# Smoothing, gated retention and an expert-choice feed-forward layer with top-k gather

A Trainium2 kernel in raw Bass, and a series of changes to it. Each change is traced through the code, then its result is given.

The first block smooths the input, then runs gated retention over 16 items in a software pipeline: each `step` handles the item before, its own item and the item after across the five engines, with two slots for most buffers. Counting semaphores order every engine against the others and, where a buffer is reused, an engine against itself. The second block finds a threshold per expert in 16 counting rounds, builds each expert's list of 1024 token rows with one-hot matmuls, gathers those rows by indirect DMA, applies two matmuls with Gelu, and scatter-adds the weighted result into the output. Experts alternate between two slots, while `block_hot`, `weight` and `y_sum` exist once and are guarded by waits on counts.

## The inputs

The reference program's inputs, by name, type and shape:

~~~text
x: float32 [16, 32, 750]
L0_tok_W_ve: float32 [128, 32]
L0_tok_b_ve: float32 [128]
L0_tok_W_lin: float32 [128, 128]
L0_tok_b_lin: float32 [128]
L0_attn_wq: float32 [128, 128]
L0_attn_bq: float32 [128]
L0_attn_wk: float32 [128, 128]
L0_attn_bk: float32 [128]
L0_attn_wv: float32 [128, 128]
L0_attn_bv: float32 [128]
L0_attn_wg: float32 [128, 128]
L0_attn_bg: float32 [128]
L0_ffn_Wr: float32 [128, 8]
L0_ffn_W1: float32 [8, 128, 512]
L0_ffn_b1: float32 [8, 512]
L0_ffn_W2: float32 [8, 512, 128]
L0_ffn_b2: float32 [8, 128]
~~~

## The kernel

This version passes the check below. Parts that the changes do not touch are left out, as marked.

~~~python
from contextlib import ExitStack
import numpy as np
import concourse.bass as bass
from concourse import mybir
F32 = mybir.dt.float32
BF16 = mybir.dt.bfloat16
I32 = mybir.dt.int32
U32 = mybir.dt.uint32
ALU = mybir.AluOpType
ACT = mybir.ActivationFunctionType
AX_X = mybir.AxisListType.X
B, CH, T, D = 16, 32, 750, 128
H, DH = 8, 16
C = 125
NC = T // C
HALF = NC // 2
N = B * T
E, F, CAP = 8, 512, 1024
FT = F // 128
G = CAP // 128
TILES = N // C
ROW = D + E
ALPHA = 0.1
EPS = 1e-5
ROUNDS = 16
class Item:
    def __init__(self, no, pair, slot):
        self.no, self.pair, self.slot = no, pair, slot
def item(no):
    return Item(no, no // 2, no % 2)
UNITS = ["h0", "h1", "x0", "x1", "q0", "q1", "k0", "k1", "t0", "t1", "v0", "v1", "v2", "s0", "s1", "b0", "b1", "lg"]
FRONT = UNITS[:15]
def bank_of(unit):
    return UNITS.index(unit) % 3
def item_of(step, unit):
    return step + 1 if unit in FRONT else step - 1
def before_in_bank(step, unit):
    at, found = UNITS.index(unit), []
    while True:
# ... lines 40 to 46 left out
        if not absent:
            found.append((former, item_of(step, former)))
            if former in FRONT:
                return found
def early(it, n):
    return isinstance(it.no, int) and it.no < n
CONSTS = {}
def constants():
    p = np.arange(128)
    head = p // DH
    gamma = 1.0 - 2.0 ** (-5.0 - head.astype(np.float64))
    i = np.arange(C)
    parts = {
        "ident": np.eye(128),
        "keep": (p[:, None] >= i[None, :]),
        "q_decay": gamma[:, None] ** (-i[None, :]) / np.sqrt(DH),
        "k_decay": gamma[:, None] ** i[None, :],
        "chunk_decay": gamma[:, None] ** C,
        "odd_head": (head[:, None] % 2 == 1),
        "block_decay": (head[:, None] == head[None, :]) * gamma[:, None] ** C,
        "same_expert": (p[:, None] % E == p[None, :] % E),
        "earlier_row": (p[:, None] % E == p[None, :] % E) & (p[:, None] // E < p[None, :] // E),
        "expert_of": (p[:, None] % E == np.arange(E)[None, :]),
        "ones": np.ones((128, 128)),
        "steps": np.broadcast_to(0.25 ** np.arange(1, ROUNDS + 2)[None, :], (128, ROUNDS + 1)),
        "k_of": np.broadcast_to(np.arange(1, 4)[None, :], (128, 3)),
        "bound": np.broadcast_to(np.array([N - CAP, N - CAP, N - 2 * CAP])[None, :], (128, 3)),
        "partition": p[:, None],
        "half": np.full((128, NC), -0.5),
    }
    at = 0
    cols = []
    for name, a in parts.items():
        CONSTS[name] = (at, a.shape[1])
        at += a.shape[1]
        cols.append(a.astype(np.float32))
    return np.ascontiguousarray(np.concatenate(cols, axis=1))
def constants16():
    import ml_dtypes
    slot = np.arange(128)
    block = np.arange(G)
    tile = np.array([[b * NC + c for b in range(B)] for c in range(NC)]).reshape(-1)
    row = np.concatenate([slot, block, tile])
    return np.ascontiguousarray(np.broadcast_to(row[None, :], (128, row.size)).astype(ml_dtypes.bfloat16))
def program(nc, x, w_ve, b_ve, w_lin, b_lin, wq, bq, wk, bk, wv, bv, wg, bg, wr, w1, b1, w2, b2,
            consts, consts16, out):
    constants()
    smooth_dram = nc.dram_tensor("smooth_dram", (B, CH, T), F32).ap()
    rows_dram = nc.dram_tensor("rows_dram", (N, ROW), F32).ap()
# ... lines 96 to 100 left out
    with ExitStack() as ctx:
        def sb(name, shape, dt=F32):
            return ctx.enter_context(nc.sbuf_tensor(name, shape, dt))
        def psum(name, shape, dt=F32):
            return ctx.enter_context(nc.psum_tensor(name, shape, dt))
        def sem(name):
            return ctx.enter_context(nc.semaphore(name))
        cst = sb("cst", [128, consts.shape[1]])
        cst16 = sb("cst16", [128, consts16.shape[1]], BF16)
        def const(name, rows=128):
            at, n = CONSTS[name]
            return cst[0:rows, at:at + n]
# ... lines 113 to 126 left out
        def s1(name, shape, dt=F32):
            return stage1.enter_context(nc.sbuf_tensor(name, shape, dt))
# ... lines 129 to 158 left out
        def p1(name, shape):
            return stage1.enter_context(nc.psum_tensor(name, shape, F32))
# ... lines 161 to 200 left out
        def chunk(c):
            return slice(c * C, (c + 1) * C)
        def items_of_loop(i, odd):
            if odd:
                return Item(i * 2 + 1, i, 1), Item(i * 2 + 2, i + 1, 0), Item(i * 2 + 3, i + 1, 1)
            return Item(i * 2, i, 0), Item(i * 2 + 1, i, 1), Item(i * 2 + 2, i + 1, 0)
        def all_steps(eng, step):
            step(None, None, item(0))
            step(None, item(0), item(1))
            with eng.Fori(0, (B - 2) // 2) as i:
                for odd in range(2):
                    step(*items_of_loop(i, odd))
            step(item(B - 2), item(B - 1), None)
            step(item(B - 1), None, None)
        def step_no(before, own, after):
            return own.no if own else (after.no - 1 if after else before.no + 1)
        @block.sync
        def _(sp):
            sp.dma_start(cst[:, :], consts).then_inc(consts_in, 16)
            for k, (dst, src) in enumerate([
                    (weight_in[:, 4, :], w_lin), (ve_in[:, :], w_ve), (bve_in[:, :], b_ve.unsqueeze(1)),
                    (blin_in[:, :], b_lin.unsqueeze(0)),
                    (weight_in[:, 0, :], wq), (weight_in[:, 1, :], wk), (weight_in[:, 2, :], wv),
                    (weight_in[:, 3, :], wg), (w_col[:, 0:1], bq.unsqueeze(1)), (w_col[:, 1:2], bk.unsqueeze(1)),
                    (v_bias[:, :], bv.unsqueeze(0).broadcast_to([C, D])),
                    (g_bias[:, :], bg.unsqueeze(0).broadcast_to([C, D])),
                    (wr_sb[:, :], wr), (cst16[:, :], consts16)]):
                sp.dma_start(dst, src).then_inc(consts_in, 16)
            for j in range(4):
                sp.wait_ge(smooth_done, j + 1)
                sp.dma_start(smooth_rows[j * 128:(j + 1) * 128, :], smooth[:, j, :]).then_inc(smooth_out, 16)
            sp.wait_ge(smooth_out, 64)
            def step(before, own, after):
                if after:
                    if not early(after, 2):
                        sp.wait_ge(filled["h1"], after.no - 1)
                    sp.dma_start(s_in[after.slot][0:CH, :],
                                 smooth_dram[bass.ds(after.no, 1)].rearrange("a c t -> (a c) t")
                                 ).then_inc(s_loaded[after.slot], 16)
                if before:
                    sp.wait_ge(h2_done, before.no + 1)
                    sp.dma_start(out_items[bass.ds(before.no, 1)].rearrange("a p c d -> (a p) c d"),
                                 h2_sb[before.slot][:, :, :]).then_inc(h2_out[before.slot], 16)
                    sp.wait_ge(xn2_done, before.no + 1)
                    sp.wait_ge(logits_done, before.no + 1)
                    sp.dma_start(row_items[bass.ds(before.no, 1)].rearrange("a p c d -> (a p) c d"),
                                 row_sb[before.slot][:, :, :]).then_inc(rows_out[before.slot], 16)
            all_steps(sp, step)
            for k in range(2):
                sp.wait_ge(h2_out[k], 16 * B // 2)
                sp.wait_ge(rows_out[k], 16 * B // 2)
        @block.tensor
        def _(pe):
            pe.wait_ge(consts_in, 16 * 15)
            pe.transpose(bank[0][:, 0:D], weight_in[:, 4, :], ident).then_inc(setup_pe, 1)
            for k in range(4):
# ... lines 257 to 265 left out
            def claim(step, unit):
                for former, no in before_in_bank(step, unit):
                    pe.wait_ge(read[former], no + 1)
                return bank[bank_of(unit)]
            def scores(own, c):
                done = own.no * NC + (NC - 1 - c)
                if c == NC - 1:
                    pe.wait_ge(read["q1"], own.no + 1)
                    pe.wait_ge(q_odd_done, own.no + 1)
                    pe.wait_ge(read["k1"], own.no + 1)
                for h in range(H):
# ... lines 277 to 289 left out
            def values(own, c):
# ... lines 291 to 298 left out
                pe.wait_ge(low_masked, done + 1)
                pe.wait_ge(high_masked, done + 1)
                for h in range(H):
                    cols = slice(h * DH, (h + 1) * DH)
# ... lines 303 to 317 left out
                def x_units():
                    pe.wait_ge(xn_done, after.no + 1)
                    for k in range(2):
                        ps = claim(n, f"x{k}")
                        for c in range(HALF):
                            m = pe.transpose(ps[:, chunk(c)], xn[:, k * HALF + c, :], ident[0:C, 0:C])
                        m.then_inc(filled[f"x{k}"], 1)
                def project(name, w):
                    for k in range(2):
                        ps = claim(n, f"{name}{k}")
                        pe.wait_ge(read[f"x{k}"], after.no + 1)
                        pe.matmul(ps[:, 0:HALF * C], wT[:, w, :], xT[after.slot][:, k * HALF * C:(k + 1) * HALF * C],
                                  start=True, stop=True).then_inc(filled[f"{name}{k}"], 1)
# ... lines 331 to 338 left out
                def vg_units():
                    for k in range(3):
                        ps = claim(n, f"v{k}")
                        for c in range(2):
                            m = pe.matmul(ps[0:C, c * 2 * D:(c + 1) * 2 * D], xT[after.slot][:, chunk(2 * k + c)],
                                          wT[:, 2:4, :], start=True, stop=True)
                        m.then_inc(filled[f"v{k}"], 1)
# ... lines 346 to 402 left out
        def _(act):
# ... lines 404 to 413 left out
            def step(before, own, after):
                n = step_no(before, own, after)
                def copy_out(it, unit, dst, rows, cols):
                    act.wait_ge(filled[unit], it.no + 1)
                    act.copy(dst, bank[bank_of(unit)][0:rows, 0:cols]).then_inc(read[unit], 1)
                def high_scores(c):
                    done = own.no * NC + (NC - 1 - c)
                    act.wait_ge(high_scored, done + 1)
                    if not (isinstance(done, int) and done < 2):
                        act.wait_ge(out_done, done - 1)
                    act.copy(prob[c % 2][:, H // 2:H, :].rearrange("p (g e) i -> p g (e i)", e=2),
                             ps_score[0:C, 2:4, 0:2 * C]).then_inc(high_copied, 1)
                if own:
                    high_scores(5)
                if after:
                    if not early(after, 2):
                        act.wait_ge(h2_done, after.no - 1)
                    for k in range(2):
                        copy_out(after, f"h{k}", h_sb[after.slot][:, k * HALF:(k + 1) * HALF, :].rearrange("p c d -> p (c d)"),
                                 C, HALF * D)
                if own:
                    high_scores(4)
                    high_scores(3)
                if after:
                    if not early(after, 2):
                        act.wait_ge(filled["v2"], after.no - 1)
                    for k in range(2):
                        copy_out(after, f"x{k}", xT[after.slot][:, k * HALF * C:(k + 1) * HALF * C], D, HALF * C)
                if own:
                    high_scores(2)
                    high_scores(1)
                if after:
                    if not early(after, 2):
                        act.wait_ge(out_done, after.no * NC - NC)
                    for k in range(2):
                        copy_out(after, f"t{k}", k_tok[after.slot][:, k * HALF:(k + 1) * HALF, :].rearrange("p c d -> p (c d)"),
                                 C, HALF * D)
                if own:
                    high_scores(0)
                if after:
                    act.wait_ge(read["v2"], after.no + 1)
                    if not early(after, 2):
                        act.wait_ge(gated, after.no * NC - NC)
                    act.activation(gate[after.slot][:, :, :], gate_in[:, :, :], ACT.Silu).then_inc(gate_done, 1)
                if before:
                    for k in range(2):
                        if k == 0 and not early(before, 1):
                            act.wait_ge(filled["lg"], before.no)
                        copy_out(before, f"b{k}", x2T[:, k * HALF * C:(k + 1) * HALF * C], D, HALF * C)
            all_steps(act, step)
        @block.gpsimd
        def _(pool):
            pool.memset(s_in[0][CH:CH + 1, :], 1.0)
            pool.memset(s_in[1][CH:CH + 1, :], 1.0).then_inc(ones_set, 1)
            pool.wait_ge(consts_in, 16 * 15)
            def step(before, own, after):
                def high_mask(c):
                    done = own.no * NC + (NC - 1 - c)
                    pool.wait_ge(high_copied, done + 1)
                    p = prob[c % 2][:, H // 2:H, :]
                    pool.tensor_tensor(p, p, const("keep", C).unsqueeze(1).broadcast_to([C, H // 2, C]),
                                       ALU.mult).then_inc(high_masked, 1)
                def inverse_root(moments_ready, done, m, r):
                    pool.wait_ge(moments_ready, done)
                    return pool.tensor_tensor(r[:, :], m[:, :, 1], const("half", C), ALU.pow)
                if own:
                    high_mask(5)
                if before:
                    pool.wait_ge(gated, before.no * NC + NC)
                    if not early(before, 2):
                        pool.wait_ge(h2_out[before.slot], before.pair * 16)
                        pool.wait_ge(rows_out[before.slot], before.pair * 16)
                    pool.tensor_tensor(h2_sb[before.slot][:, :, :], h_sb[before.slot][:, :, :], attn[:, :, :],
                                       ALU.add).then_inc(h2_done, 1)
                if after:
                    inverse_root(moments_step, 2 * after.no + 2, moments, rstd).then_inc(rstd_done, 1)
                if own:
                    high_mask(4)
                    high_mask(3)
                if before:
                    inverse_root(moments2_step, 2 * before.no + 2, moments2, rstd2).then_inc(rstd2_done, 1)
                if own:
                    high_mask(2)
                if after:
                    pool.wait_ge(read["q0"], after.no + 1)
                    pool.wait_ge(read["q1"], after.no + 1)
                    pool.tensor_tensor(q_odd[after.slot][:, :], q_dec[after.slot][:, :],
                                       const("odd_head").broadcast_to([D, T]), ALU.mult).then_inc(q_odd_done, 1)
                if own:
                    high_mask(1)
                    high_mask(0)
            all_steps(pool, step)
        @block.vector
        def _(dve):
            dve.memset(keep9[:, :], 1.0 - ALPHA)
            dve.memset(diff[:, 0:1], 0.0).then_inc(scan_step, 1)
            for j in range(4):
                dve.wait_ge(x_in[j], 16)
                if j:
                    dve.wait_ge(smooth_done, j)
# ... lines 514 to 524 left out
                dve.tensor_tensor(smooth[:, j, :], fwd[:, :], bwd[:, :], ALU.add).then_inc(smooth_done, 1)
            dve.wait_ge(consts_in, 16 * 15)
            def step(before, own, after):
                n = step_no(before, own, after)
                def low_scores(c):
                    done = own.no * NC + (NC - 1 - c)
                    dve.wait_ge(low_scored, done + 1)
                    if not (isinstance(done, int) and done < 2):
                        dve.wait_ge(out_done, done - 1)
                    keep = const("keep", C).unsqueeze(1).unsqueeze(1).broadcast_to([C, 2, 2, C])
                    dve.tensor_tensor(prob[c % 2][:, 0:H // 2, :].rearrange("p (g e) i -> p g e i", e=2),
                                      ps_score[0:C, 0:2, 0:2 * C].rearrange("p g (e i) -> p g e i", e=2),
                                      keep, ALU.mult).then_inc(low_masked, 1)
                def states():
                    st = state[after.slot]
                    for k, (lo, hi) in enumerate(((1, NC - 1), (0, 1))):
                        dve.wait_ge(filled[f"s{k}"], after.no + 1)
                        dve.tensor_tensor(st[:, lo:hi, :],
                                          bank[bank_of(f"s{k}")][:, 0:(hi - lo) * D].rearrange("p (c d) -> p c d", d=D),
                                          const("block_decay").unsqueeze(1).broadcast_to([D, hi - lo, D]),
                                          ALU.mult).then_inc(read[f"s{k}"], 1)
                    dve.wait_ge(read["s1"], after.no + 1)
                    for k, c in enumerate(range(NC - 3, -1, -1)):
                        if k:
                            dve.wait_ge(state_step, after.no * (NC - 3) + k)
                        i = dve.scalar_tensor_tensor(st[:, c, :], st[:, c + 1, :], const("chunk_decay"), st[:, c, :],
                                                     ALU.mult, ALU.add)
                        i.then_inc(state_done if c == 0 else state_step, 1)
                def gated_out(c):
                    done = own.no * NC + (NC - 1 - c)
                    if c == NC - 1:
                        dve.wait_ge(gate_done, own.no + 1)
                        if not early(own, 1):
                            dve.wait_ge(h2_done, own.no)
                    dve.wait_ge(out_done, done + 1)
                    dve.tensor_tensor(attn[:, c, :], ps_out[0:C, 0:D],
                                      gate[own.slot][:, c, :], ALU.mult).then_inc(gated, 1)
                def norm_stats(src, st, st_done, mo, mo_step, no):
                    for c in range(NC):
                        i = dve.bn_stats(st[:, c, :], src[:, c, :])
                    i.then_inc(st_done, 1)
                    dve.wait_ge(consts_in, 16 * 15)
                    dve.wait_ge(st_done, no + 1)
                    for c in range(NC):
                        i = dve.bn_aggr(mo[:, c, :], st[:, c, :])
                    i.then_inc(mo_step, 1)
                    dve.wait_ge(mo_step, 2 * no + 1)
                    dve.tensor_scalar(mo[:, :, 1], mo[:, :, 1], EPS, None, ALU.add).then_inc(mo_step, 1)
                def normalise(dst, src, mo, r, r_done, done, no):
                    dve.wait_ge(r_done, no + 1)
                    for c in range(NC):
                        i = dve.tensor_scalar(dst[:, c, 0:D], src[:, c, :], mo[:, c, 0:1], r[:, c:c + 1],
                                              ALU.subtract, ALU.mult)
                    i.then_inc(done, 1)
                def projected(unit, k, dst, bias, decay):
# ... lines 580 to 582 left out
                    dve.scalar_tensor_tensor(
                        dst[:, cols].rearrange("p (c i) -> p c i", i=C),
                        bank[b][:, 0:HALF * C].rearrange("p (c i) -> p c i", i=C), bias,
                        decay.unsqueeze(1).broadcast_to([128, HALF, C]), ALU.add, ALU.mult).then_inc(read[unit], 1)
                if own:
                    low_scores(5)
# ... lines 589 to 597 left out
                if after:
                    if not early(after, 1):
                        dve.wait_ge(filled["x1"], after.no)
                    normalise(xn, h_sb[after.slot], moments, rstd, rstd_done, xn_done, after.no)
# ... lines 602 to 607 left out
                if before:
                    if not early(before, 2):
                        dve.wait_ge(rows_out[before.slot], before.pair * 16)
                    normalise(row_sb[before.slot], h2_sb[before.slot], moments2, rstd2, rstd2_done, xn2_done,
                              before.no)
                if after:
                    if not early(after, 2):
                        dve.wait_ge(out_done, after.no * NC - NC)
                    for k in range(2):
# ... lines 617 to 622 left out
                if after:
                    if not early(after, 1):
                        dve.wait_ge(gate_done, after.no)
                    for k in range(3):
# ... lines 627 to 631 left out
                        dve.tensor_tensor(gate_in[:, 2 * k:2 * k + 2, :], ps[:, :, 1, :],
                                          g_bias[:, :].unsqueeze(1).broadcast_to([C, 2, D]), ALU.add).then_inc(read[f"v{k}"], 1)
                if own:
                    low_scores(0)
# ... lines 636 to 647 left out
        def s2(name, shape, dt=F32):
            return ctx.enter_context(nc.sbuf_tensor(name, shape, dt))
# ... lines 650 to 670 left out
        row_counts = s2("row_counts", [128, 2])
        offsets = s2("offsets", [128, 3])
        sure_rank = s2("sure_rank", [128, T])
        band_rank = s2("band_rank", [128, T])
        place = s2("place", [128, T])
        place_tok = s2("place_tok", [C, E, TILES], I32)
        place_int = s2("place_int", [C, E, TILES], I32)
        block16 = s2("block16", [C, E, TILES], BF16)
        slot16 = s2("slot16", [C, E, TILES], BF16)
        slot_hot = [s2(f"slot_hot{k}", [C, TILES, 128], BF16) for k in range(2)]
        block_hot = s2("block_hot", [C, TILES, G], BF16)
        block_val = [s2(f"block_val{k}", [C, TILES, 2 * G], BF16) for k in range(2)]
        carrier = s2("carrier", [1, 1])
        idx_tile = s2("idx_tile", [128, G])
        idx = [s2(f"idx{k}", [128, G], U32) for k in range(2)]
        taken = [s2(f"taken{k}", [128, G, ROW]) for k in range(2)]
        takenT = s2("takenT", [D, CAP])
        hidden = s2("hidden", [128, FT, CAP])
        weight_exp = s2("weight_exp", [128, G])
        weight = s2("weight", [128, G])
        y_sum = s2("y_sum", [128, G, D])
        y = [s2(f"y{k}", [128, G, D]) for k in range(2)]
        w1_sb = [s2(f"w1_sb{k}", [D, F]) for k in range(2)]
        w2_sb = [s2(f"w2_sb{k}", [128, FT, D]) for k in range(2)]
        b1_sb = [s2(f"b1_sb{k}", [128, FT]) for k in range(2)]
        b2_sb = [s2(f"b2_sb{k}", [128, D]) for k in range(2)]
        banks = [psum(f"bank2_{k}", [128, 512]) for k in range(8)]
# ... lines 698 to 710 left out
        counted_act = sem("counted_act")
        totals_done = sem("totals_done")
        round_step = sem("round_step")
        rows_counted = sem("rows_counted")
        offsets_done = sem("offsets_done")
        place_done = sem("place_done")
        place_turned = sem("place_turned")
        split_step = sem("split_step")
        hot_step = sem("hot_step")
        hot_done = sem("hot_done")
        idx_ps = sem("idx_ps")
        idx_step = sem("idx_step")
        carried = sem("carried")
        idx_done = sem("idx_done")
        taken_in = [sem(f"taken_in{k}") for k in range(2)]
        taken_turned = sem("taken_turned")
        takenT_done = sem("takenT_done")
        hidden_ps = sem("hidden_ps")
        hidden_done = sem("hidden_done")
        weight_step = sem("weight_step")
        weight_done = sem("weight_done")
        y_ps = sem("y_ps")
        y_step = sem("y_step")
        y_done = sem("y_done")
        added = [sem(f"added{k}") for k in range(2)]
        weights_in = [sem(f"weights_in{k}") for k in range(2)]
        block = ctx.enter_context(nc.Block())
        def all_experts(eng, step):
            with eng.Fori(0, E // 2 - 1) as i:
                step(Item(i * 2, i, 0), False)
                step(Item(i * 2 + 1, i, 1), False)
            step(item(E - 2), True)
            step(item(E - 1), True)
        @block.sync
        def _(sp):
            def load(it):
                if not early(it, 2):
                    sp.wait_ge(y_done, 2 * (it.no - 1))
                for dst, src in ((w1_sb, w1), (w2_sb, w2), (b1_sb, b1), (b2_sb, b2)):
                    a = src[bass.ds(it.no, 1)]
                    if src is w1:
                        a = a.rearrange("a d f -> (a d) f")
                    elif src is w2:
                        a = a.rearrange("a (p t) d -> (a p) t d", t=FT)
                    elif src is b1:
                        a = a.rearrange("a (p t) -> (a p) t", t=FT)
                    else:
                        a = a.broadcast_to([128, D])
                    sp.dma_start(dst[it.slot][tuple(slice(None) for _ in a.shape)], a).then_inc(weights_in[it.slot], 16)
            load(item(0))
            load(item(1))
            with sp.Fori(1, E // 2) as i:
                load(Item(i * 2, i, 0))
                load(Item(i * 2 + 1, i, 1))
        @block.tensor
        def _(pe):
# ... lines 767 to 777 left out
            pe.wait_ge(exp_sums_done, 1)
            pe.matmul(banks[4][:, 0:E], const("ones"), exp_sums[:, :], start=True, stop=True).then_inc(sums_spread, 1)
            with pe.Fori(0, ROUNDS) as r:
                pe.wait_ge(counted_dve, r * 2 + 2)
# ... lines 782 to 793 left out
            def index(it):
                pe.wait_ge(hot_done, it.no + 1)
                pe.wait_ge(idx_done, it.no)
                for t in range(TILES):
                    m = pe.matmul(ps_idx[:, 0:2 * G], slot_hot[it.slot][:, t, :], block_val[it.slot][:, t, :],
                                  start=(t == 0), stop=(t == TILES - 1))
                m.then_inc(idx_ps, 1)
            pe.wait_ge(split_step, 2)
            index(item(0))
            def step(it, last):
                if not (last and it.slot == 1):
                    index(Item(it.no + 1, it.pair + it.slot, 1 - it.slot))
                pe.wait_ge(taken_in[it.slot], it.pair * 128 + 128)
                for k in range(2):
                    pe.wait_ge(takenT_done, it.no * 2)
                    for g in range(4):
                        m = pe.transpose(ps_T[k][:, g * 128:(g + 1) * 128], taken[it.slot][:, 4 * k + g, 0:D], ident)
                    m.then_inc(taken_turned, 1)
                pe.wait_ge(weights_in[it.slot], it.pair * 64 + 64)
                u = 0
                for k in range(2):
                    pe.wait_ge(takenT_done, it.no * 2 + k + 1)
                    for f in range(FT):
                        if u < 3:
                            pe.wait_ge(hidden_done, it.no * 8)
                        else:
                            pe.wait_ge(hidden_done, it.no * 8 + u - 2)
                        pe.matmul(ps_H[u % 3][:, :], w1_sb[it.slot][:, f * 128:(f + 1) * 128],
                                  takenT[:, k * 512:(k + 1) * 512], start=True, stop=True).then_inc(hidden_ps, 1)
                        u += 1
                for g in range(G):
                    if g % 4 == 0:
                        pe.wait_ge(hidden_done, it.no * 8 + 4 + g)
                        pe.wait_ge(y_done, it.no * 2)
                    for f in range(FT):
                        m = pe.matmul(ps_Y[g // 4][:, (g % 4) * D:(g % 4 + 1) * D],
                                      hidden[:, f, g * 128:(g + 1) * 128], w2_sb[it.slot][:, f, :],
                                      start=(f == 0), stop=(f == FT - 1), skip_group_check=True)
                    if g % 4 == 3:
                        m.then_inc(y_ps, 1)
            all_experts(pe, step)
        @block.scalar
        def _(act):
            act.wait_ge(top_done, 1)
            act.activation(scratch_act[:, :], lg_rows[:, :], ACT.Exp, bias=neg_top[:, 0:1],
                           accum_out=exp_sum[:, :]).then_inc(exp_done, 1)
            act.wait_ge(exp_done, 1)
            with act.Fori(0, ROUNDS) as r:
                act.wait_ge(thresholds_set, r + 1)
                act.activation(scratch_act[:, :], lg_rows[:, :], ACT.Sign, bias=thresholds[:, 2:3], scale=-1.0,
                               accum_out=counts[:, 2:3]).then_inc(counted_act, 1)
                act.wait_ge(counted_act, r + 1)
            def step(it, last):
                act.wait_ge(taken_in[it.slot], it.pair * 128 + 128)
                act.wait_ge(weight_done, it.no)
                act.activation(weight_exp[:, :], taken[it.slot][:, :, bass.ds(it.no + D, 1)].rearrange("p g a -> p (g a)"),
                               ACT.Exp, bias=neg_top[:, bass.ds(it.no + 1, 1)]).then_inc(weight_step, 1)
                for k in range(2):
                    act.wait_ge(taken_turned, it.no * 2 + k + 1)
                    act.wait_ge(hidden_ps, it.no * 8)
                    act.copy(takenT[:, k * 512:(k + 1) * 512], ps_T[k][:, :]).then_inc(takenT_done, 1)
                act.wait_ge(weights_in[it.slot], it.pair * 64 + 64)
                act.wait_ge(y_ps, it.no * 2)
                for u in range(2 * FT):
                    act.wait_ge(hidden_ps, it.no * 8 + u + 1)
                    k, f = u // FT, u % FT
                    act.activation(hidden[:, f, k * 512:(k + 1) * 512], ps_H[u % 3][:, :], ACT.Gelu,
                                   bias=b1_sb[it.slot][:, f:f + 1]).then_inc(hidden_done, 1)
            all_experts(act, step)
        @block.gpsimd
        def _(pool):
            last_token = pool.to_reg(N - 1)
            def carry_waits(count):
                pool.wait_ge(carried, count)
                pool.tensor_tensor(carrier[:, :], const("ones")[0:1, 0:1], const("ones")[0:1, 0:1],
                                   ALU.mult).then_inc(carried, 1)
            def take(it):
                pool.wait_ge(idx_done, it.no + 1)
                if not early(it, 2):
                    pool.wait_ge(taken_turned, it.no * 2 - 2)
                    pool.wait_ge(weight_step, it.no - 1)
                carry_waits(0 if early(it, 1) else it.no * 3 - 2)
                for g in range(G):
                    pool.indirect_dma_start(
                        out=taken[it.slot][:, g, :], out_offset=None, in_=rows_dram[:, :],
                        in_offset=bass.IndirectOffsetOnAxis(ap=idx[it.slot][:, g:g + 1], axis=0),
                        bounds_check=last_token, oob_is_err=False).then_inc(taken_in[it.slot], 16)
            take(item(0))
            def step(it, last):
                if not (last and it.slot == 1):
                    after = Item(it.no + 1, it.pair + it.slot, 1 - it.slot)
                    take(item(1) if isinstance(it.no, int) and it.no == 0 else after)
                for k in range(2):
                    pool.wait_ge(y_done, it.no * 2 + k + 1)
                    if k == 0:
                        pool.wait_ge(added[1 - it.slot], (it.pair + it.slot) * 128)
                    carry_waits(it.no * 3 + k + (1 if last and it.slot == 1 else 2))
                    for g in range(4 * k, 4 * k + 4):
                        pool.indirect_dma_start(
                            out=out_rows[:, :], out_offset=bass.IndirectOffsetOnAxis(ap=idx[it.slot][:, g:g + 1], axis=0),
                            in_=y[it.slot][:, g, :], in_offset=None, bounds_check=last_token, oob_is_err=True,
                            compute_op=ALU.add).then_inc(added[it.slot], 16)
            step(item(0), False)
            step(item(1), False)
            with pool.Fori(1, E // 2 - 1) as i:
                step(Item(i * 2, i, 0), False)
                step(Item(i * 2 + 1, i, 1), False)
            step(item(E - 2), True)
            step(item(E - 1), True)
            for k in range(2):
                pool.wait_ge(added[k], E // 2 * 128)
        @block.vector
        def _(dve):
# ... lines 907 to 920 left out
            dve.tensor_tensor(ends_sel[:, :, :], ends_all[:, :, :],
                              const("expert_of").unsqueeze(1).broadcast_to([128, 2, E]), ALU.mult).then_inc(dve_step, 1)
            dve.tensor_scalar(neg_top[:, 1:1 + E], ends_all[:, 0, :], -1.0, None, ALU.mult)
            dve.wait_ge(dve_step, 4)
# ... lines 925 to 931 left out
            dve.wait_ge(dve_step, 7)
            dve.scalar_tensor_tensor(thresholds[:, :], const("k_of"), width[:, 0:1], low[:, 0:1].broadcast_to([128, 3]),
                                     ALU.mult, ALU.add).then_inc(thresholds_set, 1)
            dve.wait_ge(exp_done, 1)
            dve.tensor_scalar(exp_sums[:, :], const("expert_of"), exp_sum[:, 0:1], None, ALU.mult).then_inc(exp_sums_done, 1)
            dve.wait_ge(sums_spread, 1)
            dve.reciprocal(inv_sum[:, :], banks[4][:, 0:E])
            with dve.Fori(0, ROUNDS) as r:
# ... lines 940 to 945 left out
                dve.wait_ge(totals_done, r + 1)
                dve.tensor_tensor(passed[:, :], banks[5][:, 0:3], const("bound"), ALU.is_le).then_inc(round_step, 1)
                dve.wait_ge(round_step, r * 4 + 1)
                dve.tensor_reduce(n_passed[:, :], passed[:, :], AX_X, ALU.add).then_inc(round_step, 1)
# ... lines 950 to 955 left out
                dve.scalar_tensor_tensor(thresholds[:, :], const("k_of"), width[:, 0:1],
                                         low[:, 0:1].broadcast_to([128, 3]), ALU.mult, ALU.add).then_inc(thresholds_set, 1)
            dve.scalar_tensor_tensor(high[:, :], width[:, :], 4.0, low[:, :], ALU.mult, ALU.add).then_inc(dve_step, 1)
            dve.wait_ge(dve_step, 8)
# ... lines 960 to 993 left out
            dve.tensor_copy(slot16[:, :, :], place_int[:, :, :]).then_inc(split_step, 1)
            dve.wait_ge(split_step, 6)
            slot_nos = cst16[0:C, 0:128].unsqueeze(1).broadcast_to([C, TILES, 128])
            block_nos = cst16[0:C, 128:128 + G].unsqueeze(1).broadcast_to([C, TILES, G])
            tile_nos = cst16[0:C, 128 + G:128 + G + TILES].unsqueeze(2).broadcast_to([C, TILES, G])
            def hot(it):
                if not early(it, 2):
                    dve.wait_ge(idx_ps, it.no - 1)
                mine = bass.ds(it.no, 1)
                dve.tensor_tensor(slot_hot[it.slot][:, :, :], slot_nos,
                                  slot16[:, mine, :].rearrange("p a t -> p (a t)").unsqueeze(2).broadcast_to([C, TILES, 128]),
                                  ALU.is_equal)
                dve.wait_ge(hot_done, it.no)
                dve.tensor_tensor(block_hot[:, :, :], block_nos,
                                  block16[:, mine, :].rearrange("p a t -> p (a t)").unsqueeze(2).broadcast_to([C, TILES, G]),
                                  ALU.is_equal).then_inc(hot_step, 1)
                dve.wait_ge(hot_step, it.no + 1)
                dve.tensor_scalar(block_val[it.slot][:, :, 0:G], block_hot[:, :, :], const("partition", C), None, ALU.mult)
                dve.tensor_tensor(block_val[it.slot][:, :, G:2 * G], block_hot[:, :, :], tile_nos,
                                  ALU.mult).then_inc(hot_done, 1)
            def list_out(it):
                dve.wait_ge(idx_ps, it.no + 1)
                dve.tensor_scalar(idx_tile[:, :], ps_idx[:, G:2 * G], float(C), None, ALU.mult).then_inc(idx_step, 1)
                if not early(it, 2):
                    dve.wait_ge(added[it.slot], it.pair * 128)
                dve.wait_ge(idx_step, it.no + 1)
                dve.tensor_tensor(idx[it.slot][:, :], idx_tile[:, :], ps_idx[:, 0:G], ALU.add).then_inc(idx_done, 1)
            hot(item(0))
            hot(item(1))
            list_out(item(0))
            def step(it, last):
                if not (last and it.slot == 1):
                    after = Item(it.no + 1, it.pair + it.slot, 1 - it.slot)
                    list_out(item(1) if isinstance(it.no, int) and it.no == 0 else after)
                if not last:
                    hot(Item(it.no + 2, it.pair + 1, it.slot))
                dve.wait_ge(y_done, it.no * 2)
                dve.wait_ge(weight_step, it.no + 1)
                dve.tensor_scalar(weight[:, :], weight_exp[:, :], inv_sum[:, bass.ds(it.no, 1)], None,
                                  ALU.mult).then_inc(weight_done, 1)
                for k in range(2):
                    dve.wait_ge(y_ps, it.no * 2 + k + 1)
                    dve.tensor_tensor(y_sum[:, 4 * k:4 * k + 4, :], ps_Y[k][:, :].rearrange("p (g d) -> p g d", d=D),
                                      b2_sb[it.slot][:, :].unsqueeze(1).broadcast_to([128, 4, D]), ALU.add
                                      ).then_inc(y_step, 1)
                    dve.wait_ge(y_step, it.no * 2 + k + 1)
                    if not early(it, 2) and k == 0:
                        dve.wait_ge(added[it.slot], it.pair * 128)
                    dve.tensor_tensor(y[it.slot][:, 4 * k:4 * k + 4, :], y_sum[:, 4 * k:4 * k + 4, :],
                                      weight[:, 4 * k:4 * k + 4].unsqueeze(2).broadcast_to([128, 4, D]), ALU.mult
                                      ).then_inc(y_done, 1)
            step(item(0), False)
            step(item(1), False)
            with dve.Fori(1, E // 2 - 1) as i:
                step(Item(i * 2, i, 0), False)
                step(Item(i * 2 + 1, i, 1), False)
            step(item(E - 2), True)
            step(item(E - 1), True)
_INS = ["x", "L0_tok_W_ve", "L0_tok_b_ve", "L0_tok_W_lin", "L0_tok_b_lin", "L0_attn_wq", "L0_attn_bq", "L0_attn_wk",
        "L0_attn_bk", "L0_attn_wv", "L0_attn_bv", "L0_attn_wg", "L0_attn_bg", "L0_ffn_Wr", "L0_ffn_W1", "L0_ffn_b1",
        "L0_ffn_W2", "L0_ffn_b2"]
def build(inputs):
    import concourse.bacc as bacc
    nc = bacc.Bacc("TRN2", target_bir_lowering=False, num_devices=1)
    arrays, args = {}, []
    data = {name: np.ascontiguousarray(inputs[name]) for name in _INS}
    data["L0_ffn_W1"] = np.ascontiguousarray(
        data["L0_ffn_W1"].reshape(E, D, 128, FT).transpose(0, 1, 3, 2).reshape(E, D, F))
    data["consts"] = constants()
    data["consts16"] = constants16()
    for name, a in data.items():
        arrays[f"in_{name}"] = a
        args.append(nc.dram_tensor(f"in_{name}", a.shape, mybir.dt.from_np(a.dtype), kind="ExternalInput").ap())
    args.append(nc.dram_tensor("out", (B, T, D), F32, kind="ExternalOutput").ap())
    program(nc, *args)
    return nc, arrays
def kernel(**inputs):
    from concourse.bass_utils import run_bass_kernel_spmd
    nc, arrays = build(inputs)
    r = run_bass_kernel_spmd(nc, [arrays], core_ids=[0])
    return r.results[0]["out"]
~~~

## The check

Each version is built for the chip and then run in the instruction-level simulator with its race detector on. The run must end, and the outputs must be finite and agree with the reference within bounds. A version can fail by a data race (a PSUM bank conflict among them), a semaphore race, a deadlock, NaN or inf, wrong values, a read of memory that it has not written, or a refusal by the build. The simulator fills memory that was never written with NaN and refuses most reads of bytes that still belong to an earlier tile.

## Change 1, to the kernel above

~~~diff
--- before.py
+++ after.py
@@ -1027,7 +1027,6 @@
                     list_out(item(1) if isinstance(it.no, int) and it.no == 0 else after)
                 if not last:
                     hot(Item(it.no + 2, it.pair + 1, it.slot))
-                dve.wait_ge(y_done, it.no * 2)
                 dve.wait_ge(weight_step, it.no + 1)
                 dve.tensor_scalar(weight[:, :], weight_exp[:, :], inv_sum[:, bass.ds(it.no, 1)], None,
                                   ALU.mult).then_inc(weight_done, 1)
@@ -1057,8 +1056,6 @@
     nc = bacc.Bacc("TRN2", target_bir_lowering=False, num_devices=1)
     arrays, args = {}, []
     data = {name: np.ascontiguousarray(inputs[name]) for name in _INS}
-    data["L0_ffn_W1"] = np.ascontiguousarray(
-        data["L0_ffn_W1"].reshape(E, D, 128, FT).transpose(0, 1, 3, 2).reshape(E, D, F))
     data["consts"] = constants()
     data["consts16"] = constants16()
     for name, a in data.items():
~~~

The change removes the wait on `y_done` before `weight` is written in the vector engine's expert `step`, and drops the host-side reordering of the columns of `L0_ffn_W1`. Two things are to be checked: whether the previous expert's products have finished reading `weight` before `tensor_scalar` overwrites it, and whether each hidden unit computed from `w1_sb` meets its own entries of `b1_sb` and `w2_sb`.

`weight` is a single buffer. Per expert, one `tensor_scalar` writes its 8 columns, and two products into `y` read four columns each, every product adding 1 to `y_done`. `step(item(E - 1), True)` has `last` true and slot 1, so it skips `list_out` and `hot`. Between expert 6's second product and expert 7's write stands only `dve.wait_ge(weight_step, it.no + 1)`, a wait for 8. That count comes from the scalar engine's Exp, which needs `taken_in[1]` and `weight_done` at 7; `take` for expert 7 is issued before the pool waits for `y_done` 13. The `y_step` wait at 14 covers the sum, not the product. The Trainium skill (VectorE: DVE Perf Modes) says the gap between Vector instructions is no fence. The overwrite is unordered against that read: a data race.

`b1_sb` and `w2_sb` hold unit 4p+f at partition p, tile f. Unreordered columns give unit 128f+p. This second fault shows only when outputs are compared; the race ends the run earlier.

Verdict: it fails with a data race.

Result: the version failed with a data race.

~~~text
RaceCondition: Single-core race (core 0)
WRITE(weight) without proper synchronization with prior op READ(weight) which is DVE instruction #1344, but this WRITE is only synchronized with DVE instructions through #1343.
Prior Instruction I-3622 : DVE TensorTensor wait:S[y_step]>=14 out=[dt.float32@y0_set+512:[[1024, 128], [1, 512]]] in=[dt.float32@y_sum_set+512:[[1024, 128], [1, 512]], dt.float32@weight_set+4:[[8, 128], [1, 4], [0, 128]]] op=AluOpType.mult  update:S[y_done]++1
[cut]
~~~

## Change 2, to the kernel above

~~~diff
--- before.py
+++ after.py
@@ -891,7 +891,7 @@
                     for g in range(4 * k, 4 * k + 4):
                         pool.indirect_dma_start(
                             out=out_rows[:, :], out_offset=bass.IndirectOffsetOnAxis(ap=idx[it.slot][:, g:g + 1], axis=0),
-                            in_=y[it.slot][:, g, :], in_offset=None, bounds_check=last_token, oob_is_err=True,
+                            in_=y[it.slot][:, g, :], in_offset=None, bounds_check=N - 1, oob_is_err=True,
                             compute_op=ALU.add).then_inc(added[it.slot], 16)
             step(item(0), False)
             step(item(1), False)
@@ -1003,7 +1003,6 @@
                 dve.tensor_tensor(slot_hot[it.slot][:, :, :], slot_nos,
                                   slot16[:, mine, :].rearrange("p a t -> p (a t)").unsqueeze(2).broadcast_to([C, TILES, 128]),
                                   ALU.is_equal)
-                dve.wait_ge(hot_done, it.no)
                 dve.tensor_tensor(block_hot[:, :, :], block_nos,
                                   block16[:, mine, :].rearrange("p a t -> p (a t)").unsqueeze(2).broadcast_to([C, TILES, G]),
                                   ALU.is_equal).then_inc(hot_step, 1)
~~~

The change gives the scatter into `out_rows` the integer `N - 1` as its bound in place of the register `last_token`, and removes the wait on `hot_done` inside `hot`. Two things are to be checked: whether both writes into `block_val` have finished reading `block_hot` before the next expert's comparison overwrites it, and whether `bounds_check=N - 1` sets the same limit on the scatter as `last_token`.

`block_hot` is one buffer for all experts. `hot(item(0))` writes it with a comparison that raises `hot_step` to 1, waits for that count, then reads it twice: into columns 0:G of `block_val[0]` without an increment, and into G:2G, which raises `hot_done` to 1. `hot(item(1))` follows directly. `early(it, 2)` holds, so it does not wait on `idx_ps`, and its comparison into `slot_hot[1]` waits for nothing. The comparison into `block_hot` for expert 1 comes next. The newest wait the vector engine has passed is `hot_step` at 1, which covers the first write of `block_hot` and neither read. Only issue order separates those reads from the overwrite, and issue order says nothing of their end: a data race.

`last_token` is `pool.to_reg(N - 1)`, and N is 16 * 750 = 12000, so register and integer both stand for 11999. The largest index is 125 * 95 + 124 = 11999. The scatter keeps its limit.

Verdict: it fails with a data race.

Result: the version failed with a data race.

~~~text
RaceCondition: Single-core race (core 0)
WRITE(block_hot) without proper synchronization with prior op READ(block_hot) which is DVE instruction #1265, but this WRITE is only synchronized with DVE instructions through #1263.
Prior Instruction I-3543 : DVE TensorTensor out=[dt.bfloat16@block_val0_set+8:[[1536, 125], [16, 96], [1, 8]]] in=[dt.bfloat16@block_hot_set:[[768, 125], [1, 768]], dt.bfloat16@cst16_set+136:[[232, 125], [1, 96], [0, 8]]] op=AluOpType.mult  update:S[hot_done]++1
Current Instruction I-3545 : DVE TensorTensor out=[dt.bfloat16@block_hot_set:[[768, 125], [1, 768]]] in=[dt.bfloat16@cst16_set+128:[[232, 125], [0, 96], [1, 8]], dt.bfloat16@block16_set+96:[[768, 125], [1, 96], [0, 8]]] op=AluOpType.is_equal  update:S[hot_step]++1
~~~

## Change 3, to the kernel above

~~~diff
--- before.py
+++ after.py
@@ -891,7 +891,7 @@
                     for g in range(4 * k, 4 * k + 4):
                         pool.indirect_dma_start(
                             out=out_rows[:, :], out_offset=bass.IndirectOffsetOnAxis(ap=idx[it.slot][:, g:g + 1], axis=0),
-                            in_=y[it.slot][:, g, :], in_offset=None, bounds_check=last_token, oob_is_err=True,
+                            in_=y[it.slot][:, g, :], in_offset=None, bounds_check=N - 1, oob_is_err=True,
                             compute_op=ALU.add).then_inc(added[it.slot], 16)
             step(item(0), False)
             step(item(1), False)
@@ -1027,7 +1027,6 @@
                     list_out(item(1) if isinstance(it.no, int) and it.no == 0 else after)
                 if not last:
                     hot(Item(it.no + 2, it.pair + 1, it.slot))
-                dve.wait_ge(y_done, it.no * 2)
                 dve.wait_ge(weight_step, it.no + 1)
                 dve.tensor_scalar(weight[:, :], weight_exp[:, :], inv_sum[:, bass.ds(it.no, 1)], None,
                                   ALU.mult).then_inc(weight_done, 1)
~~~

The change passes the integer `N - 1` in place of `last_token` as the bound of the scatter into `out_rows`, and removes the vector engine's wait on `y_done` before `weight` is written. Two things are to be checked: whether the scatter's `bounds_check` keeps the limit that the register gave, and whether every read of `weight` for the previous expert is over before `tensor_scalar` rewrites it.

N is 16 * 750 = 12000, and `last_token` is a register loaded once with `N - 1`, 11999. The scatter now carries that number itself. `idx` holds 125 times a tile number of 0 to 95 plus a partition of 0 to 124, so its top value is 11999. The limit is the same.

`weight` has one slot. Expert 6's product with `k` equal to 1 reads columns 4 to 7 and raises `y_done` to 14. Before it the vector engine waited for `y_step` at 14, which marks the end of the sum into `y_sum`. Expert 7 is the call `step(item(E - 1), True)`: the test `last and it.slot == 1` drops `list_out`, and `last` drops `hot`. The engine goes straight to `dve.wait_ge(weight_step, it.no + 1)`. The scalar engine gives that eighth count after the gather for expert 7, which the pool issues before it waits for `y_done` 13, and after `weight_done` 7, with no wait of its own on `y_done`. The `tensor_scalar` then rewrites all 8 columns while no awaited count marks the end of that read: a data race.

Verdict: it fails with a data race.

Result: the version failed with a data race.

~~~text
RaceCondition: Single-core race (core 0)
WRITE(weight) without proper synchronization with prior op READ(weight) which is DVE instruction #1344, but this WRITE is only synchronized with DVE instructions through #1343.
Prior Instruction I-3718 : DVE TensorTensor wait:S[y_step]>=14 out=[dt.float32@y0_set+512:[[1024, 128], [1, 512]]] in=[dt.float32@y_sum_set+512:[[1024, 128], [1, 512]], dt.float32@weight_set+4:[[8, 128], [1, 4], [0, 128]]] op=AluOpType.mult  update:S[y_done]++1
[cut]
~~~

## Change 4, to the kernel above

~~~diff
--- before.py
+++ after.py
@@ -495,10 +495,11 @@
                 if own:
                     high_mask(2)
                 if after:
+                    pool.wait_ge(consts_in, 16 * 15)
                     pool.wait_ge(read["q0"], after.no + 1)
                     pool.wait_ge(read["q1"], after.no + 1)
-                    pool.tensor_tensor(q_odd[after.slot][:, :], q_dec[after.slot][:, :],
-                                       const("odd_head").broadcast_to([D, T]), ALU.mult).then_inc(q_odd_done, 1)
+                    pool.tensor_scalar(q_odd[after.slot][:, :], q_dec[after.slot][:, :], const("odd_head"), None,
+                                       ALU.mult).then_inc(q_odd_done, 1)
                 if own:
                     high_mask(1)
                     high_mask(0)
@@ -680,7 +681,6 @@
         slot_hot = [s2(f"slot_hot{k}", [C, TILES, 128], BF16) for k in range(2)]
         block_hot = s2("block_hot", [C, TILES, G], BF16)
         block_val = [s2(f"block_val{k}", [C, TILES, 2 * G], BF16) for k in range(2)]
-        carrier = s2("carrier", [1, 1])
         idx_tile = s2("idx_tile", [128, G])
         idx = [s2(f"idx{k}", [128, G], U32) for k in range(2)]
         taken = [s2(f"taken{k}", [128, G, ROW]) for k in range(2)]
@@ -720,7 +720,6 @@
         hot_done = sem("hot_done")
         idx_ps = sem("idx_ps")
         idx_step = sem("idx_step")
-        carried = sem("carried")
         idx_done = sem("idx_done")
         taken_in = [sem(f"taken_in{k}") for k in range(2)]
         taken_turned = sem("taken_turned")
@@ -863,16 +862,11 @@
         @block.gpsimd
         def _(pool):
             last_token = pool.to_reg(N - 1)
-            def carry_waits(count):
-                pool.wait_ge(carried, count)
-                pool.tensor_tensor(carrier[:, :], const("ones")[0:1, 0:1], const("ones")[0:1, 0:1],
-                                   ALU.mult).then_inc(carried, 1)
             def take(it):
                 pool.wait_ge(idx_done, it.no + 1)
                 if not early(it, 2):
                     pool.wait_ge(taken_turned, it.no * 2 - 2)
                     pool.wait_ge(weight_step, it.no - 1)
-                carry_waits(0 if early(it, 1) else it.no * 3 - 2)
                 for g in range(G):
                     pool.indirect_dma_start(
                         out=taken[it.slot][:, g, :], out_offset=None, in_=rows_dram[:, :],
@@ -887,7 +881,6 @@
                     pool.wait_ge(y_done, it.no * 2 + k + 1)
                     if k == 0:
                         pool.wait_ge(added[1 - it.slot], (it.pair + it.slot) * 128)
-                    carry_waits(it.no * 3 + k + (1 if last and it.slot == 1 else 2))
                     for g in range(4 * k, 4 * k + 4):
                         pool.indirect_dma_start(
                             out=out_rows[:, :], out_offset=bass.IndirectOffsetOnAxis(ap=idx[it.slot][:, g:g + 1], axis=0),
~~~

The change computes `q_odd` with a `tensor_scalar` on the `odd_head` column behind a wait on `consts_in`, and removes `carry_waits` with its buffer `carrier` and semaphore `carried`. Two things are to be checked: whether the indirect DMAs of `take` and `step` still start only after the waits on `idx_done`, `taken_turned`, `weight_step`, `y_done` and `added`, and whether `tensor_scalar` forms the same product per partition.

`take` waits for `idx_done` at `it.no + 1`, and from expert 2 on for `taken_turned` at `it.no * 2 - 2` and `weight_step` at `it.no - 1`, both of which close expert `it.no - 2`, the former user of the slot. `step` waits for `y_done` at `it.no * 2 + k + 1` and for `added[1 - it.slot]`, 128 per expert from 8 scatters of 16. All these lines stay on the pool queue ahead of their DMAs. The Trainium skill (DMA: Bandwidth & Descriptors) says a semaphore wait happens on the issuing sequencer before dispatch, so each DMA starts after them. `carried` was raised and awaited only inside `carry_waits`, and `carrier` fed no other printed line; the definition and both calls go together.

`const("odd_head")` is a column of one value per partition. The old form repeated it along T; `tensor_scalar` multiplies each row by the same value. Sync issues 1 + 14 constant loads, 15 * 16 = 240, and the pool already awaited 240 at its start, so the added wait passes. Both places hold.

Verdict: it passes the check.

Result: the version passed the check.

## Change 5, on top of change 4

~~~diff
--- before.py
+++ after.py
@@ -470,9 +470,10 @@
                 def high_mask(c):
                     done = own.no * NC + (NC - 1 - c)
                     pool.wait_ge(high_copied, done + 1)
+                    pool.wait_ge(consts_in, 16 * 15)
                     p = prob[c % 2][:, H // 2:H, :]
-                    pool.tensor_tensor(p, p, const("keep", C).unsqueeze(1).broadcast_to([C, H // 2, C]),
-                                       ALU.mult).then_inc(high_masked, 1)
+                    pool.affine_select(out=p, in_=p, compare_op=ALU.is_ge, fill=0.0, base=0,
+                                       pattern=[[0, H // 2], [-1, C]], channel_multiplier=1).then_inc(high_masked, 1)
                 def inverse_root(moments_ready, done, m, r):
                     pool.wait_ge(moments_ready, done)
                     return pool.tensor_tensor(r[:, :], m[:, :, 1], const("half", C), ALU.pow)
@@ -495,9 +496,9 @@
                 if own:
                     high_mask(2)
                 if after:
-                    pool.wait_ge(consts_in, 16 * 15)
                     pool.wait_ge(read["q0"], after.no + 1)
                     pool.wait_ge(read["q1"], after.no + 1)
+                    pool.wait_ge(consts_in, 16 * 15)
                     pool.tensor_scalar(q_odd[after.slot][:, :], q_dec[after.slot][:, :], const("odd_head"), None,
                                        ALU.mult).then_inc(q_odd_done, 1)
                 if own:
@@ -861,7 +862,6 @@
             all_experts(act, step)
         @block.gpsimd
         def _(pool):
-            last_token = pool.to_reg(N - 1)
             def take(it):
                 pool.wait_ge(idx_done, it.no + 1)
                 if not early(it, 2):
@@ -871,7 +871,7 @@
                     pool.indirect_dma_start(
                         out=taken[it.slot][:, g, :], out_offset=None, in_=rows_dram[:, :],
                         in_offset=bass.IndirectOffsetOnAxis(ap=idx[it.slot][:, g:g + 1], axis=0),
-                        bounds_check=last_token, oob_is_err=False).then_inc(taken_in[it.slot], 16)
+                        bounds_check=N - 1, oob_is_err=False).then_inc(taken_in[it.slot], 16)
             take(item(0))
             def step(it, last):
                 if not (last and it.slot == 1):
@@ -884,7 +884,7 @@
                     for g in range(4 * k, 4 * k + 4):
                         pool.indirect_dma_start(
                             out=out_rows[:, :], out_offset=bass.IndirectOffsetOnAxis(ap=idx[it.slot][:, g:g + 1], axis=0),
-                            in_=y[it.slot][:, g, :], in_offset=None, bounds_check=last_token, oob_is_err=True,
+                            in_=y[it.slot][:, g, :], in_offset=None, bounds_check=N - 1, oob_is_err=True,
                             compute_op=ALU.add).then_inc(added[it.slot], 16)
             step(item(0), False)
             step(item(1), False)
~~~

The change replaces the multiplication by `keep` in `high_mask` with an `affine_select`, moves the wait on `consts_in` before `q_odd`, and passes `N - 1` instead of `last_token` to both indirect DMAs. Two things are to be checked: whether the pattern and `channel_multiplier` of `affine_select` select the elements that `keep` selected, and whether `bounds_check=N - 1` gives the gather and the scatter the limit `last_token` gave.

`prob` is C = 125 partitions wide, and `p` takes 4 heads of 125 columns. `pattern=[[0, H // 2], [-1, C]]` adds nothing per head and -1 per column, and `channel_multiplier=1` adds the partition, so the tested value is partition minus i. `ALU.is_ge` keeps the score when this is 0 or more. `keep` is 1 for `p[:, None] >= i[None, :]` and 0 elsewhere, so the kept set matches, and `fill=0.0` writes what a product with 0 wrote. The instruction works in place in SBUF after `high_copied` and still raises `high_masked`. The waits on `consts_in` ask for 240, a count the pool passed before its first step, so neither the added nor the moved one can block.

N is 16 * 750 = 12000, so `pool.to_reg(N - 1)` held 11999. Gather and scatter, its two users, now both name `N - 1`, and no printed line still uses `last_token`. `rows_dram` has rows 0 to 11999, and the largest index is 125 * 95 + 124 = 11999. Both limits stay where they were.

Verdict: it passes the check.

Result: the version passed the check.

## Change 6, on top of change 5

~~~diff
--- before.py
+++ after.py
@@ -1050,8 +1050,6 @@
     nc = bacc.Bacc("TRN2", target_bir_lowering=False, num_devices=1)
     arrays, args = {}, []
     data = {name: np.ascontiguousarray(inputs[name]) for name in _INS}
-    data["L0_ffn_W1"] = np.ascontiguousarray(
-        data["L0_ffn_W1"].reshape(E, D, 128, FT).transpose(0, 1, 3, 2).reshape(E, D, F))
     data["consts"] = constants()
     data["consts16"] = constants16()
     for name, a in data.items():
~~~

The change removes the host-side reordering of the columns of `L0_ffn_W1`, so that `w1_sb` is loaded in the order of the original array. Two things are to be checked: whether the array passed as `L0_ffn_W1` has the shape and layout that `load` expects, and whether partition `p` of hidden tile `f` is the same hidden unit in `w1_sb`, `b1_sb` and `w2_sb`.

The dropped lines reshaped `L0_ffn_W1` from (E, D, F) to (E, D, 128, FT), swapped the last two axes and flattened them to (E, D, F) again. The shape is therefore 8 by 128 by 512 with or without them, and `a d f -> (a d) f` still fills `w1_sb` of [D, F]. The load is accepted and every byte of `w1_sb` is written.

The matmul for tile f takes `w1_sb[it.slot][:, f * 128:(f + 1) * 128]`, so partition p of the hidden tile comes from column 128f + p. `b1_sb` is loaded by `a (p t) -> (a p) t` and `w2_sb` by `a (p t) d -> (a p) t d` with t = FT = 4, so their entry at partition p, tile f belongs to unit 4p + f. With the original columns, the product at p = 0, f = 1 is unit 128, yet it gets the bias of unit 1 and row 1 of W2. The two numbers agree where 127f = 3p, only units 0 and 511. The other 510 of 512 units are mismatched in every expert, so the rows added to the output hold wrong values.

Verdict: it gives wrong values.

Result: the version gave wrong values.

~~~text
output 0 (16, 750, 128): relative error 2.074e-01 (under 2e-2 is asked for); farthest at (12, 618, 105): -806.5243530273438 for 365.45703125
~~~
